# A change to a kernel

A Trainium2 kernel in Tile for eight cores. Each change is traced through the code before it is run; then its result is given, and at the end why.

## The inputs

From the reference program:

~~~python
kernel_name = 'mk_vit_tower_d1_tok_img768_r4_ec43dc'
~~~

The reference program's inputs, by name, type and shape, before any split over the cores:

~~~text
x: bfloat16 [128, 12, 224, 224]
L0_tok_channel_weights: bfloat16 [12, 192]
L0_attn_proj_w: bfloat16 [192, 192]
L0_attn_proj_b: bfloat16 [192]
L0_ffn_gate_weight: bfloat16 [8, 192]
L0_ffn_gate_bias: bfloat16 [8]
L0_ffn_w1: bfloat16 [8, 128, 192]
L0_ffn_w2: bfloat16 [8, 192, 128]
L0_ffn_w3: bfloat16 [8, 128, 192]
L0_ffn_sw1: bfloat16 [128, 192]
L0_ffn_sw2: bfloat16 [192, 128]
L0_ffn_sw3: bfloat16 [128, 192]
~~~

## The kernel

This version passes the check below. Parts that the changes do not touch are left out, as marked.

~~~python
import numpy as np
import concourse.tile as tile
import concourse.bass as bass
from concourse import mybir
from concourse.libnrt import PhysicalAddress, get_dma_mask_from_physical, logical_to_physical_core_id
A = mybir.AluOpType
F = mybir.ActivationFunctionType
AX = mybir.AxisListType
BF = mybir.dt.bfloat16
F32 = mybir.dt.float32
I32 = mybir.dt.int32
E = 8
D = 192
NK = 132
LN_EPS = 1e-5
UNITS = [4, 4, 4, 4]
def input_shard_spec():
    return {"x": (("core_a", "core_b", "hbm"), None, None, None)}
def _phys(arm, rank):
    return logical_to_physical_core_id(arm.logical - arm.logical % 8 + rank, arm.node_id_4, trn_type="TRN2")
def _constants():
    c = np.zeros((128, 288), np.float32)
    c[:, 0:128] = np.eye(128)
# ... lines 24 to 29 stand in the diff
    ci[:, 152:216] = np.tile(7 - np.arange(8), 8)
    ci[:, 216:248] = np.tile(3 - np.arange(4), 8)
    return c
def _selectors():
    c = np.zeros((128, 160), np.float32)
    for p in range(112):
        c[p, p // 8] = 1.0
    for p in range(12):
        for im in range(4):
            c[p, 32 + 32 * im + p] = 1.0
            c[p, 32 + 32 * im + 12 + p] = 1.0
    return c
def kernel(tc, ins, outs):
# ... lines 43 to 50 left out
    v, g, s_, te = nc.vector, nc.gpsimd, nc.scalar, nc.tensor
    NU = len(UNITS)
    start = [sum(UNITS[:i]) for i in range(NU)]
    with (
        tc.sbuf_pool(name="const", bufs=1) as cp,
        tc.sbuf_pool(name="xin", bufs=6) as xp,
        tc.sbuf_pool(name="work", bufs=2) as wp,
        tc.sbuf_pool(name="ffn", bufs=3) as fp,
        tc.psum_pool(name="pa", bufs=1) as pa,
        tc.psum_pool(name="pm", bufs=2) as pm,
        tc.psum_pool(name="pb", bufs=1) as pb_,
        tc.psum_pool(name="pf", bufs=4) as pf,
        tc.tile_pool(name="dr", bufs=1, space=bass.MemoryType.DRAM) as dp,
    ):
        def mm(o, l, r, start=True, stop=True, **kw):
            te.matmul(o, l, r, start=start, stop=stop, skip_group_check=True, **kw)
        def mtile(shape, dt=F32):
            return pm.tile(shape, dt, name="m", tag="m")
        xts = {}
        def load_x(u):
            for im in range(UNITS[u]):
                xt = xp.tile([128, 5760], BF, name="xt", tag="xt")[0:112, 0:5376].rearrange("p (c r j k) -> p c r j k", c=12, r=2, j=14)
                src = x[start[u] + im].rearrange("c (p r) w -> p c (r w)", r=2)
                nc.sync.dma_start(xt.rearrange("p c r j k -> p c (r j k)"), src)
                xts[u, im] = xt
        cst = cp.tile([128, 288], F32, name="cst")
        s_.dma_start(cst[:], nc.inline_tensor(_constants(), name="c_all")[:])
        sel = cp.tile([128, 160], BF, name="sel")
        g.dma_start(sel[:], nc.inline_tensor(_selectors(), name="c_sel")[:])
        cwt_ = cp.tile([12, D], BF, name="cwt_")
        s_.dma_start(cwt_[:], cw[:, :])
        gwr = cp.tile([8, D], BF, name="gwr")
        s_.dma_start(gwr[:], gw[:, :])
        pwA = cp.tile([128, D], BF, name="pwA")
        pwB = cp.tile([64, D], BF, name="pwB")
        s_.dma_start(pwA[:], pw[0:128, :])
        s_.dma_start(pwB[:], pw[128:192, :])
        load_x(0)
# ... lines 89 to 102 left out
        s_.dma_start(pbcol[:, 0:1], pb[0:128].unsqueeze(1))
        s_.dma_start(pbcol[0:64, 1:2], pb[128:192].unsqueeze(1))
        pbr = cp.tile([97, D], BF, name="pbr")
        s_.dma_start(pbr[96:97, :], pb[:].unsqueeze(0))
        gbb = cp.tile([98, E], BF, name="gbb")
        s_.dma_start(gbb[:], gb[:].unsqueeze(0).partition_broadcast(98))
        identf = cst[:, 0:128]
        negm, m0, onesv = cst[:, 128:129], cst[:, 129:130], cst[:, 148:152]
        codeE = cst[:, 152:216].bitcast(I32).rearrange("p (t e) -> p t e", e=8)
        codeG = cst[:, 216:248].bitcast(I32).rearrange("p (t e) -> p t e", e=4)
        ident = cp.tile([128, 128], BF, name="ident")
        v.tensor_copy(ident[:], identf)
        onesb = cp.tile([128, 1], BF, name="onesb")
        v.memset(onesb[:], 1.0)
        selE = cp.tile([8, E, 32], BF, name="selE")
        g.tensor_copy(selE[:], cst[0:8, 0:8].unsqueeze(2).to_broadcast([8, E, 32]))
        cwr = cp.tile([128, D], BF, name="cwr")
        cwcH = cp.tile([128, 256], BF, name="cwcH")
# ... lines 121 to 123 left out
        G1 = cp.tile([128, 4, E], BF, name="G1")
        G2 = cp.tile([128, 4, E], BF, name="G2")
        Lm = cp.tile([97, 64], BF, name="Lm")
        cTh = cp.tile([128, 2, 128], BF, name="cTh")
        cTl = cp.tile([128, 2, 128], BF, name="cTl")
        gwT = cp.tile([128, 2, E], BF, name="gwT")
        gwcT = cp.tile([128, 2, E], BF, name="gwcT")
        gbias = cp.tile([98, E], F32, name="gbias")
        def prep_a():
            t = mtile([128, D])
            mm(t[:], sel[0:12, 32:160], cwt_[:])
            v.tensor_copy(cwr[:], t[:])
            mu = cp.tile([128, 1], F32, name="mu")
            cwc = cp.tile([128, D], F32, name="cwc")
            v.tensor_reduce(mu[:], cwr[:], axis=AX.X, op=A.add)
            v.tensor_scalar(mu[:], mu[:], 1.0 / D, None, A.mult)
            v.tensor_scalar(cwc[:], cwr[:], mu[:, 0:1], None, A.subtract)
            v.tensor_copy(cwcH[:, 0:192], cwc[:])
            v.tensor_tensor(cwcL[:, 0:192], cwc[:], cwcH[:, 0:192], A.subtract)
            v.tensor_scalar(cwcL[:, 0:192], cwcL[:, 0:192], m0, None, A.mult)
            v.tensor_copy(cwcH[:, 192:256], cwcH[:, 128:192])
            v.tensor_copy(cwcL[:, 192:256], cwcL[:, 128:192])
            for a in range(3):
                v.tensor_copy(Lm[32 * a : 32 * a + 32, :], cwcH[32 * a : 32 * a + 32, a:192:3])
            v.memset(Lm[96:97, :], 1.0)
            t = mtile([128, 2, 128])
            te.transpose(t[:, 0, :], cwc[:, 0:128], identf)
            te.transpose(t[0:64, 1, :], cwc[:, 128:192], identf)
            te.transpose(t[64:128, 1, :], cwc[:, 128:192], identf)
            cTf = cp.tile([128, 2, 128], F32, name="cTf")
            v.tensor_copy(cTf[:], t[:])
            v.tensor_copy(cTh[:], cTf[:])
            v.tensor_tensor(cTl[:], cTf[:], cTh[:], A.subtract)
            t = mtile([128, 40])
# ... lines 158 to 162 left out
            v.tensor_scalar(C2[:], dif[:], m0, None, A.mult)
        def prep_g():
            gwf = cp.tile([8, 2, D], F32, name="gwf")
            mu = cp.tile([8, 1], F32, name="mug")
            v.tensor_copy(gwf[:, 0], gwr[:])
            v.tensor_reduce(mu[:], gwr[:], axis=AX.X, op=A.add)
            v.tensor_scalar(mu[:], mu[:], 1.0 / D, None, A.mult)
            v.tensor_scalar(gwf[:, 1], gwr[:], mu[:, 0:1], None, A.subtract)
            t = mtile([128, 2, 2, E])
            for k in range(2):
                te.transpose(t[:, k, 0, :], gwf[:, k, 0:128], identf[0:8, 0:8])
                te.transpose(t[0:64, k, 1, :], gwf[:, k, 128:192], identf[0:8, 0:8])
            for k, dst in enumerate((gwT, gwcT)):
                v.tensor_copy(dst[:, 0], t[:, k, 0])
                v.tensor_copy(dst[0:64, 1], t[0:64, k, 1])
            t = mtile([128, E])
            n = 0
            for c in (cTh, cTl):
                mm(t[:], c[:, 0, :], gwT[:, 0], start=(n == 0), stop=False)
                mm(t[:], c[0:64, 1, :], gwT[0:64, 1], start=False, stop=(n == 1))
                n += 1
            dif = cp.tile([128, E], F32, name="difg")
            Gh = cp.tile([128, E], BF, name="Gh")
            v.tensor_copy(Gh[:], t[:])
            v.tensor_tensor(dif[:], t[:], Gh[:], A.subtract)
            v.tensor_scalar(dif[:], dif[:], m0, None, A.mult)
            bm = cst[:, 132:148:4].unsqueeze(2).to_broadcast([128, 4, E])
            v.tensor_tensor(G1[:], Gh[:].unsqueeze(1).to_broadcast([128, 4, E]), bm, A.mult)
            v.tensor_tensor(G2[:], dif[:].unsqueeze(1).to_broadcast([128, 4, E]), bm, A.mult)
            gbmin = cp.tile([98, 1], F32, name="gbmin")
# ... lines 193 to 199 stand in the diff
                for half in range(2):
                    pr = slice(64 * half, 64 * half + 64)
                    te.transpose(t[pr, a * D : a * D + 128], pwA[:, a * 64 : a * 64 + 64], ident[:])
                    te.transpose(t[pr, a * D + 128 : a * D + 192], pwB[:, a * 64 : a * 64 + 64], ident[0:64, 0:64])
            v.tensor_copy(pwT[:, :, 256:448], t[:, 0:576].rearrange("p (a d) -> p a d", a=3))
            mu = cp.tile([128, 3], F32, name="mup")
            v.tensor_reduce(mu[:], pwT[:, :, 256:448], axis=AX.X, op=A.add)
            v.tensor_scalar(mu[:], mu[:], 1.0 / D, None, A.mult)
            v.tensor_tensor(pwT[:, :, 0:192], pwT[:, :, 256:448], mu[:].unsqueeze(2).to_broadcast([128, 3, 192]), A.subtract)
            v.tensor_copy(pwT[:, :, 192:256], pwT[:, :, 128:192])
            t = mtile([128, 4, E])
            for a in range(3):
                for half in range(2):
                    pr = slice(64 * half, 64 * half + 64)
                    mm(t[pr, a, :], pwA[:, a * 64 : a * 64 + 64], gwcT[:, 0], stop=False)
                    mm(t[pr, a, :], pwB[:, a * 64 : a * 64 + 64], gwcT[0:64, 1], start=False)
            mm(t[96:97, 3, :], pbcol[:, 0:1], gwcT[:, 0], stop=False, tile_position=(0, 96))
            mm(t[96:97, 3, :], pbcol[0:64, 1:2], gwcT[0:64, 1], start=False, tile_position=(0, 96))
            v.tensor_copy(pwT[:, :, 448:456], t[:, 0:3])
            row = cp.tile([97, 456], BF, name="row")
            r = slice(96, 97)
            mub = cp.tile([97, 1], F32, name="mub")
            v.tensor_reduce(mub[r, :], pbr[r, :], axis=AX.X, op=A.add)
            v.tensor_scalar(mub[r, :], mub[r, :], 1.0 / D, None, A.mult)
            v.tensor_scalar(row[r, 0:192], pbr[r, :], mub[r, 0:1], None, A.subtract)
            v.tensor_copy(row[r, 192:256], row[r, 128:192])
            v.tensor_copy(row[r, 256:448], pbr[r, :])
            v.tensor_copy(row[r, 448:456], t[r, 3])
            for bb in Bs:
# ... lines 229 to 242 stand in the diff
                    v.tensor_copy(dst, src)
                else:
                    s_.copy(dst, src)
            k = 0
            for e0 in range(0, 9, 4):
                n = min(4, 9 - e0)
                for raw, dst in ((w1r, w1A), (w3r, w3A)):
                    t = pf.tile([128, 1024], BF, name="ff", tag="ff")
                    for i in range(n):
                        te.transpose(t[:, i * 128 : i * 128 + 128], raw[:, e0 + i, 0:128], ident[:])
                    evac(k, dst[:, e0 : e0 + n].rearrange("p e d -> p (e d)"), t[:, 0 : n * 128])
                    k += 1
                t = pf.tile([128, 1024], BF, name="ff", tag="ff")
# ... lines 256 to 282 stand in the diff
        recvs = [dp.tile([8, n, 196, D], BF, name=f"recv{i}") for i, n in enumerate(UNITS)]
# ... lines 284 to 296 stand in the diff
            g.memset(x2[:], 0.0)
        def groups(u):
            U = UNITS[u]
# ... lines 300 to 306 stand in the diff
        def stage0(u):
            U, R, H, ims, rw = groups(u)
            xs = [xts.pop((u, im)) for im in ims]
            pt = pa.tile([128, 512], F32, name="pt", tag="pt")
            pre, P = pt[0:R, 0:168], pt[0:R, 168:364]
            for n in range(32):
                for im in ims:
                    mm(pt[rw[im], 0:168], sel[0:112, 0:32], xs[im][:, :, n % 2, :, n // 2], start=(n == 0), stop=(n == 31), tile_position=(0, 32 * im))
            X2 = X2s[u % 2]
            s_.copy(X2[0:R, :, 0:24].rearrange("p j (z c) -> p j z c", z=2), pre.rearrange("p (c j) -> p j c", j=14).unsqueeze(2).to_broadcast([R, 14, 2, 12]))
            Pv = pt[:, 168:364].rearrange("p (i j) -> p j i", j=14)
            for j in range(14):
                for im in ims:
                    mm(Pv[rw[im], j], X2[rw[im], j], identf[rw[im], 32 * im : 32 * im + 14], tile_position=(32 * im, 32 * im))
            hm = wp.tile([128, 196], BF, name="hm")
            st = wp.tile([128, 196], BF, name="st", bufs=3)
            Pf = wp.tile([128, 196], F32, name="Pf")
            s_.activation(hm[0:R], P, F.Copy, scale=negm[0:R])
# ... lines 325 to 370 stand in the diff
            hn = wp.tile([128, 196], BF, name="hn")
            s_.activation(hn[0:R], tN[0:R], F.Copy, scale=negm[0:R])
            v.tensor_tensor(Nst[0:R], tN[0:R], hn[0:R], A.add)
            cq = wp.tile([128, 64], F32, name="cq")
            qh = wp.tile([128, 64], BF, name="qh", bufs=3)
            ql = wp.tile([128, 64], BF, name="ql", bufs=3)
            v.tensor_tensor(cq[0:R], cqs[0:R], rT[0:R, 0, 0:64], A.mult)
            v.tensor_copy(qh[0:R], cq[0:R])
            v.tensor_tensor(ql[0:R], cq[0:R], qh[0:R], A.subtract)
            Ps = wp.tile([128, NK], BF, name="Ps", bufs=3)
            v.tensor_tensor(Ps[0:R], Pf[0:R, 64:196], rT[0:R, 1, 64:196], A.mult)
            mv = pb_.tile([66, 2, 128], BF, name="a2", tag="a2")
            for ch in range(2):
# ... lines 384 to 392 stand in the diff
            rw = [slice(32 * im, 32 * im + 32) for im in ims]
            q2 = [slice(64 * (im % 2), 64 * (im % 2) + 64) for im in ims]
            S = state[u]
            stq, st, Nst, qh, ql, Ps, vT, rs = (S[k] for k in ("stq", "st", "Nst", "qh", "ql", "Ps", "vT", "rs"))
            eb = wp.tile([128, H, NK], BF, name="eb")
            sm = wp.tile([128, H], F32, name="sm")
            for h in range(H):
                sc = mtile([128, NK])
                for im in (2 * h, 2 * h + 1):
                    kw = dict(tile_position=(32 * im, 64 * (im % 2)))
                    mm(sc[q2[im]], qh[rw[im], :], Nst[rw[im], 64:196], stop=False, **kw)
                    mm(sc[q2[im]], ql[rw[im], :], Nst[rw[im], 64:196], start=False, **kw)
                mx = wp.tile([128, 1], F32, name="mx")
                v.tensor_reduce(mx[:], sc[:], axis=AX.X, op=A.max, negate=True)
                th = wp.tile([128, NK], F32, name="th")
                dn = wp.tile([128, NK], F32, name="dn")
                s_.activation(th[:], sc[:], F.Tanh, bias=mx[:, 0:1])
# ... lines 410 to 416 stand in the diff
                for ch in range(2):
# ... lines 418 to 434 stand in the diff
                for o, c in ((b1, slice(0, 256)), (b2, slice(256, 456))):
                    for i2 in range(2):
                        for a in range(3):
# ... lines 438 to 444 stand in the diff
                mm(hq[:, X, :], cwcH[0:R, d], stq[0:R].rearrange("p i t -> p (i t)"), start=(X == 0), stop=False)
                mm(hq[:, X, :], cwcL[0:R, d], stq[0:R].rearrange("p i t -> p (i t)"), start=False, stop=False)
            for im in ims:
# ... lines 448 to 565 stand in the diff
                f3 = pf.tile([128, 2, 64 * U], F32, name="ff", tag="ff")
                for k in range(n):
# ... lines 568 to 598 stand in the diff
                    im = 2 * h + i2
# ... lines 600 to 606 stand in the diff
        with tc.collective(replica_groups=[list(range(8))], shared_outs=[r[:] for r in recvs], sems=NU) as cc:
            def parts(dst, u):
                n = UNITS[u]
                yield dst[:, 64:192].rearrange("n p d -> p n d"), outk[u][:]
                for i2 in range(2):
                    yield dst[i2:n:2, 0:64].rearrange("h t d -> t h d"), outq[u][64 * i2 : 64 * i2 + 64]
                for im in range(n):
                    yield dst[im, 192:196], outl[u][4 * im : 4 * im + 4]
            def exchange(u):
                if u < NU:
                    for d_, s__ in parts(out[start[u] : start[u] + UNITS[u]], u):
                        nc.sync.dma_start(d_, s__)
                for arm in tc.SwitchCoreId([POOL], n=256):
                    rank = arm.logical % 8
                    if rank == 0:
                        if u > 0:
                            k = u - 1
                            c0, n = start[k], UNITS[k]
                            tot = (3 + n) * sum(bin(get_dma_mask_from_physical(_phys(arm, r), arm.pa.phys)).count("1") for r in range(1, 8))
                            cc.wait_entry_barrier(synchronizes=[recvs[k][:]])
                            cc.wait_inc(cc.sems[k], tot, acquire=[recvs[k][:]])
                            nc.gpsimd.dma_start(
                                out.rearrange("(r b) t d -> r b (t d)", r=8)[1:8, c0 : c0 + n].rearrange("r b f -> r (b f)").rearrange("r (a f) -> a r f", a=16),
                                recvs[k][1:8].rearrange("r n t d -> r (n t d)").rearrange("r (a f) -> a r f", a=16),
                            )
                    elif u < NU:
                        pa_ = PhysicalAddress.from_phys(_phys(arm, 0), node_id=arm.node_id_4)
                        for d_, s__ in parts(recvs[u][rank], u):
                            cc.remote_dma(
                                d_, s__,
# ... lines 637 to 666 stand in the diff
~~~

## The check

Each version is built for the chip and then run in the instruction-level simulator with its race detector on. The run must end, and the outputs must be finite and agree with the reference within bounds. A version can fail by a data race, a semaphore race, a deadlock, NaN or inf, wrong values, a read of memory that it has not written, or a refusal by the build. The simulator fills memory that was never written with NaN and refuses most reads of bytes that still belong to an earlier tile. Tile gives a tile its slot at its first write; tiles of one tag take their slots in the order in which the code first writes them, while other ready work may be reordered; a deadlock over slots is found when the kernel is built.

## Change 1, to the kernel above

~~~diff
--- before.py
+++ after.py
@@ -24,6 +24,8 @@
     for p in range(128):
         c[p, 128] = -1.0 if 12 <= p % 32 < 24 else 0.0
         c[p, 129] = 1.0 if p % 32 < 12 else 0.0
+        c[p, 130 + p // 32 % 2] = 1.0
+        c[p, 250], c[p, 251] = -0.5, -2.0
         c[p, 132 + 4 * (p // 32) : 136 + 4 * (p // 32)] = 1.0
         c[p, 148 + p // 32] = 1.0 / D if p % 32 < 12 else 0.0
     ci = c.view(np.int32)
@@ -193,7 +195,7 @@
             v.tensor_reduce(gbmin[:], gbb[:], axis=AX.X, op=A.min)
             v.tensor_scalar(gbias[:], gbb[:], gbmin[:, 0:1], 1.0, A.subtract, A.add)
         pwT = cp.tile([128, 3, 456], BF, name="pwT")
-        Bs = [cp.tile([97, 4, 456], BF, name=f"Bs{i}") for i in range(3)]
+        Bs = [cp.tile([97, 4, 456], BF, name=f"Bs{i}") for i in range(2)]
         def prep_p():
             t = mtile([128, 1024], BF)
             for a in range(3):
@@ -229,14 +231,10 @@
                 s_.copy(bb[r, :, :], row[r, :].unsqueeze(1).to_broadcast([1, 4, 456]))
         w1A = cp.tile([128, 9, 128], BF, name="w1A")
         w3A = cp.tile([128, 9, 128], BF, name="w3A")
-        wB1 = cp.tile([128, 9, 128], BF, name="wB1")
-        wB3 = cp.tile([128, 9, 128], BF, name="wB3")
-        g.memset(wB1[64:128], 0.0)
-        g.memset(wB3[0:64], 0.0)
+        wB = cp.tile([128, 9, 128], BF, name="wB")
         w2T = cp.tile([128, 9, D], BF, name="w2T")
-        M1 = cp.tile([128, 9, 128], BF, name="M1")
-        M3 = cp.tile([128, 9, 128], BF, name="M3")
-        M3z = cp.tile([128, 4, 9, 128], BF, name="M3z")
+        M1z = cp.tile([128, 2, 9, 128], BF, name="M1z")
+        M3z = cp.tile([128, 2, 9, 128], BF, name="M3z")
         def prep_weights():
             def evac(k, dst, src):
                 if k % 2 == 0:
@@ -256,27 +254,26 @@
                 for i in range(n):
                     te.transpose(t[0:64, i * 128 : i * 128 + 128], w1r[:, e0 + i, 128:192], ident[:])
                     te.transpose(t[64:128, i * 128 : i * 128 + 128], w3r[:, e0 + i, 128:192], ident[:])
-                evac(0, wB1[0:64, e0 : e0 + n].rearrange("p e d -> p (e d)"), t[0:64, 0 : n * 128])
-                evac(1, wB3[64:128, e0 : e0 + n].rearrange("p e d -> p (e d)"), t[64:128, 0 : n * 128])
+                evac(k, wB[:, e0 : e0 + n].rearrange("p e d -> p (e d)"), t[:, 0 : n * 128])
+                k += 1
                 t = pf.tile([128, 1024], BF, name="ff", tag="ff")
                 for i in range(n):
                     te.transpose(t[:, i * D : i * D + 128], w2rA[:, e0 + i], ident[:])
                     te.transpose(t[:, i * D + 128 : i * D + 192], w2rB[:, e0 + i], ident[0:64, 0:64])
                 evac(k, w2T[:, e0 : e0 + n].rearrange("p e d -> p (e d)"), t[:, 0 : n * D])
                 k += 1
-                for wA, wB, half, dst in ((w1A, wB1, 0, M1), (w3A, wB3, 1, M3)):
+                for wA, half, dst in ((w1A, 0, M1z), (w3A, 1, M3z)):
                     pr = slice(64 * half, 64 * half + 64)
                     t = pf.tile([128, 512], F32, name="ff", tag="ff")
                     o = t[:, 0 : n * 128]
-                    ra = wA[:, e0 : e0 + n].rearrange("p e d -> p (e d)")
-                    rb = wB[pr, e0 : e0 + n].rearrange("p e d -> p (e d)")
-                    mm(o, cTh[:, 0, :], ra, stop=False)
-                    mm(o, cTh[pr, 1, :], rb, start=False)
+                    mm(o, cTh[:, 0, :], wA[:, e0 : e0 + n].rearrange("p e d -> p (e d)"), stop=False)
+                    mm(o, cTh[pr, 1, :], wB[pr, e0 : e0 + n].rearrange("p e d -> p (e d)"), start=False)
                     hm = wp.tile([128, 512], BF, name="hmw", bufs=1)
+                    M = wp.tile([128, 512], BF, name="Mw", bufs=1)
                     s_.activation(hm[:, 0 : n * 128], o, F.Copy, scale=negm)
-                    v.tensor_tensor(dst[:, e0 : e0 + n].rearrange("p e d -> p (e d)"), o, hm[:, 0 : n * 128], A.add)
-            for im in range(4):
-                s_.activation(M3z[:, im], M3[:], F.Copy, scale=cst[:, 132 + 4 * im : 133 + 4 * im])
+                    v.tensor_tensor(M[:, 0 : n * 128], o, hm[:, 0 : n * 128], A.add)
+                    for k2 in range(2):
+                        v.tensor_scalar(dst[:, k2, e0 : e0 + n].rearrange("p e d -> p (e d)"), M[:, 0 : n * 128], cst[:, 130 + k2 : 131 + k2], None, A.mult)
         Az = [cp.tile([128, 2, 2, 32], BF, name=f"Az{i}") for i in range(2)]
         for az in Az:
             g.memset(az[:], 0.0)
@@ -284,13 +281,6 @@
         outk = [cp.tile([128, n, D], BF, name=f"outk{i}") for i, n in enumerate(UNITS)]
         outq = [cp.tile([128, n // 2, D], BF, name=f"outq{i}") for i, n in enumerate(UNITS)]
         outl = [cp.tile([4 * n, D], BF, name=f"outl{i}") for i, n in enumerate(UNITS)]
-        def rsqrt(y, a, x_):
-            v.tensor_scalar(y.bitcast(I32), x_.bitcast(I32), 1, None, A.logical_shift_right)
-            v.tensor_scalar(y.bitcast(I32), y.bitcast(I32), -1, 0x5F376908, A.mult, A.add)
-            for c in (1.50087896, 1.50000057):
-                v.scalar_tensor_tensor(a, y, -0.5, y, A.mult, A.mult)
-                v.tensor_tensor(a, a, x_, A.mult)
-                v.scalar_tensor_tensor(y, a, c, y, A.add, A.mult)
         state = {}
         X2s = [cp.tile([128, 14, 32], F32, name=f"X2{i}") for i in range(2)]
         for x2 in X2s:
@@ -300,7 +290,7 @@
             return U, 32 * U, U // 2, range(U), [slice(32 * im, 32 * im + 32) for im in range(U)]
         def blocks(u, name, t, lo, hi, bufs=3):
             U, R, H, ims, rw = groups(u)
-            o = wp.tile([128, U, hi - lo], BF, name=name, bufs=bufs)
+            o = wp.tile([128, U, hi - lo], BF, name=name, bufs=2)
             bm = cst[0:R, 132 : 132 + 4 * U : 4].unsqueeze(2).to_broadcast([R, U, hi - lo])
             g.tensor_tensor(o[0:R], t[0:R, lo:hi].unsqueeze(1).to_broadcast([R, U, hi - lo]), bm, A.mult)
             return o
@@ -325,46 +315,82 @@
             s_.copy(Pf[0:R], P)
             v.tensor_tensor(st[0:R], P, hm[0:R], A.add)
             state[u] = dict(Pf=Pf, st=st)
+        def gate(u, name, LG, rsv, np_, n, out):
+            tl = lambda nm, w: wp.tile([np_, n, w], F32, name=nm + name)
+            bc = lambda m, k: m[:].unsqueeze(2).to_broadcast([np_, n, k])
+            g1, s, ks, t8 = (tl(nm, E) for nm in ("g1", "gs", "ks", "t8"))
+            kg, t4 = tl("kg", 4), tl("t4", 4)
+            m1, m2 = (wp.tile([np_, n], F32, name=nm + name) for nm in ("m1", "m2"))
+            v.tensor_tensor(g1[:], LG, rsv.unsqueeze(2).to_broadcast([np_, n, E]), A.mult)
+            s_.activation(g1[:], g1[:], F.Tanh, scale=0.5)
+            v.tensor_scalar(g1[:], g1[:], 0.5, 0.5, A.mult, A.add)
+            v.tensor_tensor(s[:], g1[:], gbias[0:np_].unsqueeze(1).to_broadcast([np_, n, E]), A.add)
+            sp = s[:].rearrange("p t (g k) -> p t g k", k=2)
+            v.tensor_tensor(kg[:], sp[:, :, :, 0], sp[:, :, :, 1], A.add)
+            v.scalar_tensor_tensor(kg[:].bitcast(I32), kg[:].bitcast(I32), -4, codeG[0:np_, 0:n], A.bitwise_and, A.bitwise_or)
+            v.scalar_tensor_tensor(ks[:].bitcast(I32), s[:].bitcast(I32), -8, codeE[0:np_, 0:n], A.bitwise_and, A.bitwise_or)
+            v.tensor_reduce(m1[:], kg[:], axis=AX.X, op=A.max)
+            v.tensor_tensor(t4[:], kg[:], bc(m1, 4), A.is_lt)
+            v.tensor_tensor(t4[:], t4[:], kg[:], A.mult)
+            v.tensor_reduce(m1[:], t4[:], axis=AX.X, op=A.max)
+            v.tensor_tensor(t4[:], kg[:], bc(m1, 4), A.is_ge)
+            v.tensor_tensor(
+                ks[:].rearrange("p t (g k) -> p t g k", k=2), ks[:].rearrange("p t (g k) -> p t g k", k=2),
+                t4[:].unsqueeze(3).to_broadcast([np_, n, 4, 2]), A.mult,
+            )
+            v.tensor_reduce(m2[:], ks[:], axis=AX.X, op=A.max)
+            v.tensor_tensor(t8[:], ks[:], bc(m2, E), A.is_lt)
+            v.tensor_tensor(t8[:], t8[:], ks[:], A.mult)
+            v.tensor_reduce(m2[:], t8[:], axis=AX.X, op=A.max)
+            v.tensor_tensor(t8[:], ks[:], bc(m2, E), A.is_ge)
+            v.tensor_tensor(t8[:], t8[:], g1[:], A.mult)
+            v.tensor_reduce(m2[:], t8[:], axis=AX.X, op=A.add)
+            v.tensor_scalar(m2[:], m2[:], 1e-6, None, A.add)
+            v.reciprocal(m2[:], m2[:])
+            v.tensor_tensor(out, t8[:], bc(m2, E), A.mult)
         def stage1(u):
             U, R, H, ims, rw = groups(u)
             S = state[u]
             Pf, st = S["Pf"], S["st"]
+            c0 = (0, 64, 130)
             ct = pb_.tile([128, 512], F32, name="a2", tag="a2")
-            CP, vt = ct[0:R, 0:196], ct[0:98, 400 : 400 + 2 * U]
+            CP, vt = ct[0:R, 0:196], ct[0:66, 400 : 400 + 3 * U]
             for im in ims:
                 mm(ct[rw[im], 0:196], C1[rw[im], :], st[rw[im], :], stop=False, tile_position=(32 * im, 32 * im))
                 mm(ct[rw[im], 0:196], C2[rw[im], :], st[rw[im], :], start=False, tile_position=(32 * im, 32 * im))
             cqs = wp.tile([128, 64], F32, name="cqs")
-            S["stq"] = blocks(u, "stq", st, 0, 64)
-            yield
             T = wp.tile([128, 196], F32, name="T")
             v.tensor_tensor(T[0:R], Pf[0:R], CP, A.mult)
             s_.activation(cqs[0:R], CP[:, 0:64], F.Copy, scale=0.125)
+            for t in range(3):
+                mm(vt[:, t * U : t * U + U], T[0:R, c0[t] : c0[t] + 66], onesv[0:R, 0:U])
+            rs = wp.tile([66, 2, 3 * U], F32, name="rs", bufs=3)
+            var = wp.tile([66, 2 * U], F32, name="var")
+            t1 = wp.tile([66, 2 * U], F32, name="t1")
+            kk = slice(U, 3 * U)
+            ve = wp.tile([66, 3 * U], F32, name="ve")
+            mh = lambda n: cst[0:66, 250:251].to_broadcast([66, n])
+            v.tensor_scalar(ve[:], vt, LN_EPS, None, A.add)
+            v.tensor_copy(var[:], vt[:, kk])
+            g.tensor_tensor(rs[:, 0], ve[:], mh(3 * U), A.pow)
+            g.tensor_scalar(t1[:], rs[:, 0, kk], 1.0, None, A.add)
+            g.tensor_tensor(t1[:], t1[:], cst[0:66, 251:252].to_broadcast([66, 2 * U]), A.pow)
+            g.tensor_scalar(t1[:], t1[:], LN_EPS, None, A.mult)
+            g.tensor_tensor(t1[:], t1[:], var[:], A.add)
+            g.tensor_tensor(rs[:, 1, kk], t1[:], mh(2 * U), A.pow)
+            S["stq"] = blocks(u, "stq", st, 0, 64)
+            RB = wp.tile([66, 5 * U, 32], F32, name="RB", bufs=1)
+            s_.copy(RB[:, 0 : 3 * U], rs[:, 0].unsqueeze(2).to_broadcast([66, 3 * U, 32]))
+            v.tensor_copy(RB[:, 3 * U : 5 * U], rs[:, 1, kk].unsqueeze(2).to_broadcast([66, 2 * U, 32]))
+            rT = pb_.tile([128, 2, 196], F32, name="a2", tag="a2")
+            for k, (w, t) in enumerate(((0, 0), (0, 1), (0, 2), (1, 1), (1, 2))):
+                n = 66 if t else 64
+                mm(rT[0:R, w, c0[t] : c0[t] + n], RB[:, k * U : k * U + U].rearrange("p i c -> p (i c)"), identf[0:66, 0:n])
+            lt = mtile([66, 2 * U, E])
             for t in range(2):
-                mm(vt[:, t * U : t * U + U], T[0:R, t * 98 : t * 98 + 98], onesv[0:R, 0:U])
-            yield
-            rs = wp.tile([98, 2, 2 * U], F32, name="rs", bufs=3)
-            ve = wp.tile([98, 2 * U], F32, name="ve")
-            a = wp.tile([98, 2 * U], F32, name="na")
-            t1 = wp.tile([98, 2 * U], F32, name="t1")
-            var = wp.tile([98, 2 * U], F32, name="var")
-            v.tensor_copy(var[:], vt)
-            v.tensor_scalar(ve[:], var[:], LN_EPS, None, A.add)
-            rsqrt(rs[:, 0], a[:], ve[:])
-            v.tensor_scalar(t1[:], rs[:, 0], 1.0, None, A.add)
-            v.tensor_tensor(a[:], t1[:], t1[:], A.mult)
-            v.tensor_tensor(ve[:], var[:], a[:], A.mult)
-            v.tensor_scalar(ve[:], ve[:], LN_EPS, None, A.add)
-            rsqrt(rs[:, 1], a[:], ve[:])
-            v.tensor_tensor(rs[:, 1], rs[:, 1], t1[:], A.mult)
-            RB = wp.tile([98, 2, 2 * U, 32], F32, name="RB", bufs=1)
-            s_.copy(RB[:, 0], rs[:, 0].unsqueeze(2).to_broadcast([98, 2 * U, 32]))
-            v.tensor_copy(RB[:, 1], rs[:, 1].unsqueeze(2).to_broadcast([98, 2 * U, 32]))
-            rT = pb_.tile([128, 2, 196], F32, name="a2", tag="a2")
-            for w in range(2):
-                for t in range(2):
-                    mm(rT[0:R, w, t * 98 : t * 98 + 98], RB[:, w, t * U : t * U + U].rearrange("p i c -> p (i c)"), identf[0:98, 0:98])
-            yield
+                k = slice(t * U, t * U + U)
+                mm(lt[:, k], st[0:R, c0[t + 1] : c0[t + 1] + 66], G1[0:R, 0:U], start=(t == 0), stop=False)
+                mm(lt[:, k], st[0:R, c0[t + 1] : c0[t + 1] + 66], G2[0:R, 0:U], start=False)
             tN = wp.tile([128, 196], F32, name="tN")
             v.tensor_tensor(tN[0:R], Pf[0:R], rT[0:R, 0], A.mult)
             Nst = wp.tile([128, 196], BF, name="Nst", bufs=3)
@@ -384,9 +410,28 @@
                 te.transpose(mv[:, ch, 0:R], Nst[0:R, 64 + 66 * ch : 130 + 66 * ch], ident[0:R, 0:R])
             vT = wp.tile([66, 2, 128], BF, name="vT", bufs=3)
             s_.copy(vT[:, :, 0:R], mv[:, :, 0:R])
-            yield
             S.update(Nst=Nst, qh=qh, ql=ql, Ps=Ps, vT=vT, rs=rs)
-            S["Psz"] = blocks(u, "Psz", Ps, 0, NK)
+            cwt = wp.tile([66, 2 * U, E], F32, name="cwt")
+            gate(u, "k", lt[:], rs[:, 1, kk], 66, 2 * U, cwt[:])
+            CWB = wp.tile([66, 2, E, U, 32], BF, name="CWB", bufs=1)
+            for ch in range(2):
+                src = cwt[:, ch * U : ch * U + U].rearrange("p i e -> p e i").unsqueeze(3).to_broadcast([66, E, U, 32])
+                if ch == 0:
+                    s_.copy(CWB[:, ch], src)
+                else:
+                    v.tensor_copy(CWB[:, ch], src)
+            Pe = wp.tile([128, E, NK], BF, name="Pe")
+            for e0, n in ((0, 2), (2, 3), (5, 3)):
+                mk = mtile([128, 3, NK])
+                for j in range(n):
+                    for ch in range(2):
+                        mm(mk[0:R, j, 66 * ch : 66 * ch + 66], CWB[:, ch, e0 + j].rearrange("p i c -> p (i c)"), ident[0:66, 0:66])
+                v.tensor_tensor(Pe[0:R, e0 : e0 + n], mk[0:R, 0:n], Ps[0:R].unsqueeze(1).to_broadcast([R, n, NK]), A.mult)
+            S["Pe"] = Pe
+            S["stk"] = blocks(u, "stk", st, 64, 192)
+            S["Nsk"] = blocks(u, "Nsk", Nst, 64, 192)
+            S["stz"] = blocks(u, "stz", st, 192, 196)
+            S["Nsz"] = blocks(u, "Nsz", Nst, 192, 196)
         def stage2(u):
             U, R, H = UNITS[u], 32 * UNITS[u], UNITS[u] // 2
             ims = range(U)
@@ -410,7 +455,6 @@
                 v.tensor_scalar(dn[:], th[:], -1.0, 1.0, A.mult, A.add)
                 v.reciprocal(dn[:], dn[:])
                 v.scalar_tensor_tensor(eb[:, h], th[:], 1.0, dn[:], A.add, A.mult, accum_out=sm[:, h : h + 1])
-                yield
             v.reciprocal(sm[:], sm[:])
             me = mtile([66, H, 2, 128], BF)
             for h in range(H):
@@ -418,17 +462,15 @@
                     te.transpose(me[:, h, ch], eb[:, h, 66 * ch : 66 * ch + 66], ident[:])
             eT = wp.tile([66, H, 2, 128], BF, name="eT", bufs=1)
             s_.copy(eT[:], me[:])
-            yield
             ap = mtile([128, H, 32])
             for im in ims:
                 for ch in range(2):
                     mm(ap[q2[im], im // 2], eT[:, im // 2, ch, q2[im]], vT[:, ch, rw[im]], start=(ch == 0), stop=(ch == 1), tile_position=(0, 64 * (im % 2)))
-            yield
             An = Az[u % 2]
             for i2 in range(2):
                 pr = slice(64 * i2, 64 * i2 + 64)
                 v.tensor_tensor(An[pr, 0:H, i2], ap[pr], sm[pr].unsqueeze(2).to_broadcast([64, H, 32]), A.mult)
-            B = Bs[u % 3]
+            B = Bs[u % 2]
             for h in range(H):
                 b1 = mtile([96, 2, 256])
                 b2 = mtile([96, 2, 200])
@@ -438,7 +480,6 @@
                             mm(o[32 * a : 32 * a + 32, i2], An[:, h, i2], pwT[:, a, c], tile_position=(0, 32 * a))
                 s_.copy(B[0:96, 2 * h : 2 * h + 2, 0:256], b1[:])
                 v.tensor_copy(B[0:96, 2 * h : 2 * h + 2, 256:456], b2[:])
-                yield
             hq = mtile([128, 2, 64 * U])
             for X in range(2):
                 d = slice(128 * X, 128 * X + 128)
@@ -448,118 +489,78 @@
                 c = slice(64 * im, 64 * im + 64)
                 for X in range(2):
                     mm(hq[:, X, c], B[0:97, im, 128 * X : 128 * X + 128], Lm[:], start=False)
-            yield
             sq = wp.tile([128, 2, 64 * U], BF, name="sq", bufs=1)
             s_.activation(sq[:], hq[:], F.Square)
             lt = mtile([128, 512])
-            LG, vq, rqT = lt[0:98, 0 : 16 * U].rearrange("p (k e) -> p k e", e=E), lt[0:64, 64 : 64 + U], lt[:, 128 : 128 + 64 * U]
-            for t in (1, 0):
-                k = slice(t * U, t * U + U)
-                mm(LG[:, k], st[0:R, t * 98 : t * 98 + 98], G1[0:R, 0:U], start=(t == 1), stop=False)
-                mm(LG[:, k], st[0:R, t * 98 : t * 98 + 98], G2[0:R, 0:U], start=False)
-            mm(LG[0:64, 0:U], Lm[:], B[0:97, 0:U, 448:456], start=False)
+            LG, vq, rqT = lt[0:64, 0 : 8 * U].rearrange("p (k e) -> p k e", e=E), lt[0:64, 64 : 64 + U], lt[:, 128 : 128 + 64 * U]
+            mm(LG, st[0:R, 0:64], G1[0:R, 0:U], stop=False)
+            mm(LG, st[0:R, 0:64], G2[0:R, 0:U], start=False, stop=False)
+            mm(LG, Lm[:], B[0:97, 0:U, 448:456], start=False)
             for im in ims:
                 c = slice(64 * im, 64 * im + 64)
                 mm(vq[:, im : im + 1], sq[:, 0, c], onesb[:], start=False, stop=False)
                 mm(vq[:, im : im + 1], sq[0:64, 1, c], onesb[0:64], start=False)
-            yield
             vv = wp.tile([64, U], F32, name="vv")
-            aq = wp.tile([64, U], F32, name="aq")
             v.tensor_scalar(vv[:], vq, 1.0 / D, LN_EPS, A.mult, A.add)
-            rsqrt(rs[0:64, 1, 0:U], aq[:], vv[:])
+            g.tensor_tensor(rs[0:64, 1, 0:U], vv[:], cst[0:64, 250:251].to_broadcast([64, U]), A.pow)
             for im in ims:
                 mm(rqT[:, 64 * im : 64 * im + 64], rs[0:64, 1, im : im + 1].to_broadcast([64, 128]), identf[0:64, 0:64], start=False)
-            yield
             rqs = wp.tile([128, 64 * U], F32, name="rqs")
             s_.copy(rqs[:], rqT)
             nq = wp.tile([128, 2, 64 * U], BF, name="nq")
             v.tensor_tensor(nq[:], hq[:], rqs[:].unsqueeze(1).to_broadcast([128, 2, 64 * U]), A.mult)
-            T2 = 2 * U
-            g1 = wp.tile([98, T2, E], F32, name="g1")
-            v.tensor_tensor(g1[:], LG, rs[:, 1].unsqueeze(2).to_broadcast([98, T2, E]), A.mult)
-            s_.activation(g1[:], g1[:], F.Tanh, scale=0.5)
-            v.tensor_scalar(g1[:], g1[:], 0.5, 0.5, A.mult, A.add)
-            s = wp.tile([98, T2, E], F32, name="gs")
-            v.tensor_tensor(s[:], g1[:], gbias[:].unsqueeze(1).to_broadcast([98, T2, E]), A.add)
-            sp = s[:].rearrange("p t (g k) -> p t g k", k=2)
-            kg = wp.tile([98, T2, 4], F32, name="kg")
-            t4 = wp.tile([98, T2, 4], F32, name="t4")
-            m1 = wp.tile([98, T2], F32, name="m1")
-            v.tensor_tensor(kg[:], sp[:, :, :, 0], sp[:, :, :, 1], A.add)
-            v.scalar_tensor_tensor(kg[:].bitcast(I32), kg[:].bitcast(I32), -4, codeG[0:98, 0:T2], A.bitwise_and, A.bitwise_or)
-            bc = lambda m, n: m[:].unsqueeze(2).to_broadcast([98, T2, n])
-            v.tensor_reduce(m1[:], kg[:], axis=AX.X, op=A.max)
-            v.tensor_tensor(t4[:], kg[:], bc(m1, 4), A.is_lt)
-            v.tensor_tensor(t4[:], t4[:], kg[:], A.mult)
-            v.tensor_reduce(m1[:], t4[:], axis=AX.X, op=A.max)
-            v.tensor_tensor(t4[:], kg[:], bc(m1, 4), A.is_ge)
-            ks = wp.tile([98, T2, E], F32, name="ks")
-            t8 = wp.tile([98, T2, E], F32, name="t8")
-            m2 = wp.tile([98, T2], F32, name="m2")
-            v.scalar_tensor_tensor(ks[:].bitcast(I32), s[:].bitcast(I32), -8, codeE[0:98, 0:T2], A.bitwise_and, A.bitwise_or)
-            v.tensor_tensor(
-                ks[:].rearrange("p t (g k) -> p t g k", k=2), ks[:].rearrange("p t (g k) -> p t g k", k=2),
-                t4[:].unsqueeze(3).to_broadcast([98, T2, 4, 2]), A.mult,
-            )
-            v.tensor_reduce(m2[:], ks[:], axis=AX.X, op=A.max)
-            v.tensor_tensor(t8[:], ks[:], bc(m2, E), A.is_lt)
-            v.tensor_tensor(t8[:], t8[:], ks[:], A.mult)
-            v.tensor_reduce(m2[:], t8[:], axis=AX.X, op=A.max)
-            v.tensor_tensor(t8[:], ks[:], bc(m2, E), A.is_ge)
-            v.tensor_tensor(t8[:], t8[:], g1[:], A.mult)
-            v.tensor_reduce(m2[:], t8[:], axis=AX.X, op=A.add)
-            v.tensor_scalar(m2[:], m2[:], 1e-6, None, A.add)
-            v.reciprocal(m2[:], m2[:])
-            cwt = wp.tile([98, T2, E], BF, name="cwt")
-            v.tensor_tensor(cwt[:], t8[:], bc(m2, E), A.mult)
-            yield
-            mc = mtile([E, U, 196], BF)
+            cwt = wp.tile([64, U, E], BF, name="cwtq")
+            gate(u, "q", LG, rs[0:64, 1, 0:U], 64, U, cwt[:])
+            mc = mtile([E, U, 64], BF)
             for im in ims:
-                for t in range(2):
-                    te.transpose(mc[:, im, t * 98 : t * 98 + 98], cwt[:, t * U + im], ident[0:98, 0:98])
-            cT = wp.tile([E, U, 196], BF, name="cT", bufs=1)
+                te.transpose(mc[:, im], cwt[:, im], ident[0:64, 0:64])
+            cT = wp.tile([E, U, 64], BF, name="cT", bufs=1)
             s_.copy(cT[:], mc[:])
-            yield
             dQ = dp.tile([E, U, 64], BF, name="dQ", tag="dQ", bufs=2)
-            nc.sync.dma_start(dQ[:], cT[:, :, 0:64])
+            nc.sync.dma_start(dQ[:], cT[:])
             cwQ = wp.tile([128, E, 64 * U], BF, name="cwQ")
             nc.sync.dma_start(cwQ[:].rearrange("p e t -> p (e t)"), dQ[:].rearrange("e i t -> (e i t)").unsqueeze(0).partition_broadcast(128))
-            Pe = wp.tile([128, E, NK], BF, name="Pe")
-            for e0, n in ((0, 2), (2, 3), (5, 3)):
-                mk = mtile([128, 3, NK])
-                for j in range(n):
-                    for im in ims:
-                        mm(mk[rw[im], j], selE[:, e0 + j], cT[:, im, 64:196], tile_position=(0, 32 * im))
-                v.tensor_tensor(Pe[0:R, e0 : e0 + n], mk[0:R, 0:n], Ps[0:R].unsqueeze(1).to_broadcast([R, n, NK]), A.mult)
-                yield
-            S.update(B=B, nq=nq, cwQ=cwQ, Pe=Pe)
-            S["stk"] = blocks(u, "stk", st, 64, 192, 2)
-            S["Nsk"] = blocks(u, "Nsk", Nst, 64, 192, 2)
-            S["stz"] = blocks(u, "stz", st, 192, 196, 2)
-            S["Nsz"] = blocks(u, "Nsz", Nst, 192, 196, 2)
-        def stage3(u):
-            U, R, H = UNITS[u], 32 * UNITS[u], UNITS[u] // 2
-            ims = range(U)
-            rw = [slice(32 * im, 32 * im + 32) for im in ims]
-            S = state.pop(u)
-            stq, stk, stz, Nsk, Nsz, Ps, Psz, B, nq, cwQ, Pe = (S[k] for k in ("stq", "stk", "stz", "Nsk", "Nsz", "Ps", "Psz", "B", "nq", "cwQ", "Pe"))
+            S.update(B=B, nq=nq, cwQ=cwQ)
+        def stage3k(u):
+            U, R, H, ims, rw = groups(u)
+            S = state[u]
+            stk, stz, Nsk, Nsz, Ps, Pe = (S[k] for k in ("stk", "stz", "Nsk", "Nsz", "Ps", "Pe"))
             gk = wp.tile([128, 9 * U, NK], BF, name="gk", bufs=1)
             gv = gk[:].rearrange("p (e i) t -> p e i t", i=U)
             for e0 in range(0, 9, 3):
-                for im in ims:
-                    r = rw[im]
-                    f1 = pf.tile([128, 3, NK], F32, name="ff", tag="ff")
-                    f3 = pf.tile([128, 3, NK], F32, name="ff", tag="ff")
+                for k in range(2):
+                    f = {(w, h): pf.tile([128, 3, NK], F32, name="ff", tag="ff") for w in (1, 3) for h in range(H)}
                     for j in range(3):
                         e = e0 + j
-                        mm(f1[:, j], M1[0:R, e], Psz[0:R, im])
-                        mm(f3[:, j], M3z[0:R, im, e], Ps[0:R] if e == 0 else Pe[0:R, e - 1])
-                    sl = fp.tile([128, 3, NK], BF, name="sl")
-                    s_.activation(sl[:], f1[:], F.Silu)
-                    v.tensor_tensor(gv[:, e0 : e0 + 3, im], f3[:], sl[:], A.mult)
-                    yield
+                        for w, M in ((1, M1z), (3, M3z)):
+                            for h in range(H):
+                                r = slice(64 * h, 64 * h + 64)
+                                mm(f[w, h][:, j], M[r, k, e], Pe[r, e - 1] if w == 3 and e else Ps[r])
+                    for h in range(H):
+                        sl = fp.tile([128, 3, NK], BF, name="sl")
+                        s_.activation(sl[:], f[1, h][:], F.Silu)
+                        v.tensor_tensor(gv[:, e0 : e0 + 3, 2 * h + k], f[3, h][:], sl[:], A.mult)
             gl = wp.tile([128, 9 * U, 4], BF, name="gl", bufs=1)
             g.tensor_copy(gl[:], gk[:, :, 128:132])
+            for h in range(H):
+                y = pf.tile([128, 2, D], F32, name="ff", tag="ff")
+                for i2 in range(2):
+                    im = 2 * h + i2
+                    mm(y[:, i2], stk[0:R, im], cwr[0:R, :], start=(i2 == 0), stop=False)
+                    mm(y[:, i2], Nsk[0:R, im], cwcH[0:R, 0:192], start=False, stop=False)
+                    for e in range(9):
+                        mm(y[:, i2], gk[:, e * U + im, 0:128], w2T[:, e], start=False, stop=(e == 8))
+                s_.copy(outk[u][:, 2 * h : 2 * h + 2], y[:])
+            yl = pf.tile([4 * U, D], F32, name="ff", tag="ff")
+            mm(yl[:], stz[0:R].rearrange("p i t -> p (i t)"), cwr[0:R, :], stop=False)
+            mm(yl[:], Nsz[0:R].rearrange("p i t -> p (i t)"), cwcH[0:R, 0:192], start=False, stop=False)
+            for e in range(9):
+                mm(yl[:], gl[:, e * U : e * U + U].rearrange("p i t -> p (i t)"), w2T[:, e], start=False, stop=(e == 8))
+            s_.copy(outl[u][:], yl[:])
+        def stage3q(u):
+            U, R, H, ims, rw = groups(u)
+            S = state.pop(u)
+            stq, B, nq, cwQ = (S[k] for k in ("stq", "B", "nq", "cwQ"))
             gq = wp.tile([128, 9, 64 * U], BF, name="gq", bufs=1)
             for e0, n in ((0, 1), (1, 2), (3, 2), (5, 2), (7, 2)):
                 f1 = pf.tile([128, 2, 64 * U], F32, name="ff", tag="ff")
@@ -568,31 +569,13 @@
                     mm(f1[:, k], w1A[:, e0 + k], nq[:, 0], start=(k == 0), stop=False)
                     mm(f3[:, k], w3A[:, e0 + k], nq[:, 0], start=(k == 0), stop=False)
                 for k in range(n):
-                    mm(f1[:, k], wB1[:, e0 + k], nq[:, 1], start=False)
-                    mm(f3[:, k], wB3[:, e0 + k], nq[:, 1], start=False)
+                    mm(f1[:, k], wB[0:64, e0 + k], nq[0:64, 1], start=False)
+                    mm(f3[:, k], wB[64:128, e0 + k], nq[64:128, 1], start=False)
                 sl = fp.tile([128, 2, 64 * U], BF, name="slq")
                 s_.activation(sl[:, 0:n], f1[:, 0:n], F.Silu)
                 v.tensor_tensor(gq[:, e0 : e0 + n], f3[:, 0:n], sl[:, 0:n], A.mult)
                 if e0:
                     g.tensor_tensor(gq[:, e0 : e0 + n], gq[:, e0 : e0 + n], cwQ[:, e0 - 1 : e0 - 1 + n], A.mult)
-                yield
-            for h in range(H):
-                y = pf.tile([128, 2, D], F32, name="ff", tag="ff")
-                for i2 in range(2):
-                    im = 2 * h + i2
-                    mm(y[:, i2], stk[0:R, im], cwr[0:R, :], start=(i2 == 0), stop=False)
-                    mm(y[:, i2], Nsk[0:R, im], cwcH[0:R, 0:192], start=False, stop=False)
-                    for e in range(9):
-                        mm(y[:, i2], gk[:, e * U + im, 0:128], w2T[:, e], start=False, stop=(e == 8))
-                    yield
-                s_.copy(outk[u][:, 2 * h : 2 * h + 2], y[:])
-            yl = pf.tile([4 * U, D], F32, name="ff", tag="ff")
-            mm(yl[:], stz[0:R].rearrange("p i t -> p (i t)"), cwr[0:R, :], stop=False)
-            mm(yl[:], Nsz[0:R].rearrange("p i t -> p (i t)"), cwcH[0:R, 0:192], start=False, stop=False)
-            for e in range(9):
-                mm(yl[:], gl[:, e * U : e * U + U].rearrange("p i t -> p (i t)"), w2T[:, e], start=False, stop=(e == 8))
-            s_.copy(outl[u][:], yl[:])
-            yield
             y = pf.tile([128, H, D], F32, name="ff", tag="ff")
             for h in range(H):
                 for i2 in range(2):
@@ -600,7 +583,6 @@
                     pr = slice(64 * i2, 64 * i2 + 64)
                     mm(y[pr, h], stq[0:R, im], cwr[0:R, :], start=(h == 0), stop=False, tile_position=(0, 64 * i2))
                     mm(y[pr, h], Lm[:], B[0:97, im, 256:448], start=False, stop=False, tile_position=(0, 64 * i2))
-                yield
                 for e in range(9):
                     mm(y[:, h], gq[:, e, 128 * h : 128 * h + 128], w2T[:, e], start=False, stop=(e == 8))
             s_.copy(outq[u][:], y[:])
@@ -637,30 +619,28 @@
                                 remote_sem=cc.sems[u], pid=pa_.pnc, routing_id=pa_.rid,
                                 dma_engine_mask=get_dma_mask_from_physical(arm.pa.phys, _phys(arm, 0)),
                             )
-            def run(gen):
-                for _ in gen:
-                    pass
             prep_a()
             prep_g()
             prep_p()
-            def chain(u):
+            def keys(u):
                 stage0(u)
                 if u + 2 < NU:
                     load_x(u + 2)
-                run(stage1(u))
-                run(stage2(u))
+                stage1(u)
             load_x(1)
-            stage0(0)
-            load_x(2)
-            run(stage1(0))
+            keys(0)
             prep_weights()
-            run(stage2(0))
-            chain(1)
-            chain(2)
-            run(stage3(0))
+            stage2(0)
+            keys(1)
+            stage2(1)
+            stage3k(0)
+            stage3q(0)
             exchange(0)
-            chain(3)
             for u in range(1, NU):
-                run(stage3(u))
+                if u + 1 < NU:
+                    keys(u + 1)
+                    stage2(u + 1)
+                stage3k(u)
+                stage3q(u)
                 exchange(u)
             exchange(NU)
~~~

### Trace

**1. The hunks, in order.**
- Constants: columns 130, 131 (parity masks), 250 and 251 (-0.5, -2.0).
- `Bs`: three tiles become two, indexed `u % 2`.
- Weights: `wB1`/`wB3` merge into `wB`; `M1`, `M3` and the four-copy `M3z` become `M1z`, `M3z` of [128, 2, 9, 128], with a new scratch tile `Mw`.
- `rsqrt` is removed; `blocks` uses `bufs=2`.
- `gate` becomes a function with per-name work tiles.
- `stage1`: three 66-token windows, `A.pow` on GpSimd, `RB` of 5U blocks, and the key gate and `Pe` move here (new `lt`, `mk`, tag "m").
- `stage2`: `LG` shrinks from 98 to 64 partitions, and `vq`, `rqT` share its bank.
- `stage3` splits into `stage3k` and `stage3q`; the schedule is reordered and the generators go.

**2. Constants.** Column 130 + p//32%2 gives 1 to images of that parity. The existing writes take 132..147, 148..151, 152..215 and 216..247, so 130, 131, 250 and 251 are not overwritten in a row of 288.

**3. Rotation of the buffers.** The order is keys(0), stage2(0), keys(1), stage2(1), stage3k(0), stage3q(0), then keys(2), stage2(2), stage3k(1), stage3q(1). `Bs[0]` is written again in stage2(2), after its last reader in stage3q(0). `stq`, `stk`, `Nsk`, `stz`, `Nsz` and `Pe` have two slots; the third tile is first written in keys(2), after unit 0's readers. For u = 3 the slots of unit 1 were read in the trip u = 1. Two slots suffice.

**4. Weights.** Does `wB` have every byte? `w1r` is transposed into `t[0:64]` and `w3r` into `t[64:128]`, and evac copies all 128 partitions for e0 = 0, 4, 8 (n = 4, 4, 1). `Mw` is written by the add of `o` and `hm`, then masked into both `k2` halves. In stage3q the K=64 products use `wB[0:64]` with `nq[0:64, 1]` into `f1` and `wB[64:128]` with `nq[64:128, 1]` into `f3`. The two row halves write different PSUM tiles, so the row-tile collision is not met.

**5. stage1 statistics.** Windows c0 = 0, 64, 130 each span 66 tokens. With U = 4, `vt` is columns 400..411 of `ct`, inside 512. `ve` and `var` are copied to SBUF by VectorE before GpSimd touches them, so GpSimd reads no PSUM. `rs[:, 0]` is filled for 12 columns and `rs[:, 1, kk]` for columns 4..11. The algebra: (var + eps·(1+r)^-2)^-0.5 equals (1+r)/sqrt(var(1+r)^2+eps), the former result. Whether the builder takes `pow` on GpSimd is not stated in the printed lines.

**6. `RB` and `rT`.** Blocks 0..2 hold rs0 for three windows, 3 and 4 hold rs1 for windows 1 and 2. The five matmuls fill `rT[.,0]` columns 0..63, 64..129, 130..195 and `rT[.,1]` columns 64..195. Readers take `rT[.,0]` and `rT[0:R, 1, 64:196]`. The unwritten part `rT[.,1,0:64]` has no reader.

**7. Key gate.** `lt` in stage1 starts with `start=(t == 0)` over 66 partitions, clearing quadrants 0..2; the t = 1 products cover the same quadrants at columns 32..63, where bits are clear. `gate` receives 66 × 8 × 8; `codeE` has 8 × 8 and `codeG` 8 × 4 entries, so n = 8 fits. `CWB[:, ch, e]` times `ident[0:66, 0:66]` gives row 32i+c the weight of image i. `mk` columns 0..131 are all written before the multiply into `Pe`.

**8. stage3k.** For each `k`, four `ff` tiles are first written in the order (1,0), (1,1), (3,0), (3,1); `pf` has four. Rows 0:64 go to h = 0 tiles and 64:128 to h = 1 tiles, in separate banks. Masked `M1z[r, k, e]` picks image 2h + k, and `gv[..., 2 * h + k]` receives it. First trip e0 = 0 uses `Ps` for e = 0; the last, e0 = 6, uses `Pe[r, 5..7]`. Slots free after Silu and the product; no cycle appears.

**9. The `LG` bank in stage2.** Which matmul clears the written bits for `rqT`? The lines are
`mm(LG, st[0:R, 0:64], G1[0:R, 0:U], stop=False)`, then `vq` with `start=False`, then
`mm(rqT[:, 64 * im : 64 * im + 64], rs[0:64, 1, im : im + 1].to_broadcast([64, 128]), identf[0:64, 0:64], start=False)`.
`LG` is `lt[0:64, ...]`. `rqT` is `lt[:, 128 : 128 + 64 * U]`, 128 partitions. Page "PSUM — Partial Sum Buffer" of the Trainium skill says that a first matmul clears the bits of the whole bank only in the 32-partition quadrants it writes. With 64 output partitions that is quadrants 0 and 1. The removed code's first product wrote 98 partitions, which touch all four. Nothing now clears quadrants 2 and 3 for this tile.

For `vq` (64 partitions) the clear is enough. For `rqT`, partitions 64..127 take whatever bits the slot's earlier tiles left.

**10. What those bits are.** The tag "m" tiles, in first-write order after stage1, are `sc`, `sc`, `me`, `ap`, then `b1`, `b2`, `b1`, `b2`, `hq`, `lt`. `hq` stays live until `nq` is formed, so `lt` takes the other of the two slots, whose last user was a `b1` or a `b2`. In alternation from the start of the unit it is `b2`.

`b2` is [96, 2, 200], written by `mm(o[32 * a : 32 * a + 32, i2], ...)` with the default start. In quadrant 2 (a = 2) the i2 = 0 product sets columns 0..199, then the i2 = 1 product clears the bank's bits and sets 200..399. Nothing clears them later. `rqT` covers columns 128..383 with U = 4. Columns 128..199 overwrite; columns 200..383 on partitions 64..95 add the inverse deviation onto the data of `b2`. Were `b1` the earlier user, columns 256..511 would be set, and 256..383 would be hit.

Quadrant 3 is not written by `b1` or `b2`. In this alternation the previous user there is `ap`, at columns 0..63, outside `rqT`, so partitions 96..127 come out right.

**11. Consequence.** `s_.copy(rqs[:], rqT)` copies those sums, and `nq` multiplies `hq` by them. For u = 0, tokens from column 72 on (part of image 1 and all of images 2 and 3) are scaled wrongly in partitions 64..95. `nq[:, 0]` enters every query expert product, and `nq[64:128, 1]` enters `f3`. `gq` and then `outq` carry the error in every unit, on every core. The stale values are finite attention projections, so no NaN is produced. All PE writes follow in order and Tile waits for the slot's readers, so no race arises.

**12. Weighing.** The uncleared quadrants 2 and 3 under `rqT` are met in stage2(0) on every schedule, because `hq` forces `lt` into a bank of `b1`/`b2`. The forecast is finite but wrong query outputs. A simulator that counts accumulation as a read of an earlier tile's bytes would report it as such, which is the second possibility. A build refusal over `pow` ranks third, with nothing printed to support it.

Verdict before the run: it gives wrong values (chance of passing: 9 in 100).

### Result

The version read memory that it had not written, or went out of bounds.

~~~text
concourse.bass_interp.WorkerFailure: Worker process crashed during simulation: 1 (exit code 1), 2 (exit code 1), 3 (exit code 1), 4 (exit code 1), 5 (exit code 1), 6 (exit code 1), 7 (exit code 1), 8 (exit code 1)
Worker 1 raised RuntimeError: Attempt to read data for psum tensor m_881 (id: 43) accessed memory that's potentially conflicting with
- m_851 (line 70, id: 41)
(The other workers' errors are in this exception's `raised`, and on stderr.)
~~~

## Trying a fix

Steps 9 and 10 found this fault. Counting PSUM tiles in code order up to `stage2(0)` makes `lt` the 43rd and the second `b2` the 41st, matching `m_881` (id 43) and `m_851` (id 41, line 70). The first `LG` product must again clear all four quadrants.

~~~diff
--- before.py
+++ after.py
@@ -494,5 +494,5 @@
             lt = mtile([128, 512])
             LG, vq, rqT = lt[0:64, 0 : 8 * U].rearrange("p (k e) -> p k e", e=E), lt[0:64, 64 : 64 + U], lt[:, 128 : 128 + 64 * U]
-            mm(LG, st[0:R, 0:64], G1[0:R, 0:U], stop=False)
+            mm(lt[:, 0 : 8 * U].rearrange("p (k e) -> p k e", e=E), st[0:R, 0:128], G1[0:R, 0:U], stop=False)
             mm(LG, st[0:R, 0:64], G2[0:R, 0:U], start=False, stop=False)
             mm(LG, Lm[:], B[0:97, 0:U, 448:456], start=False)
~~~

The first product into `lt` now has 128 output partitions, so the bits of the whole bank are clear before `rqT` and its products overwrite. Rows 0 to 63 of `LG` keep their values; rows 64 to 127 get unread numbers in columns 0 to 31, below column 128. No tile or space is added. The other printed `start=False` groups begin over all their quadrants. The risk is a later fault in `stage3k`, `stage3q` or the numbers, which this crash hid. Chance of passing: 82 in 100.

The patched version was refused by the build.

~~~text
(Matmult: I-231)Source Kernel "test_kernel:timed_kernel"File "kernel.py",line 154 [INTERNAL_ERROR] [NCC_IBIR151] PSUM partition on transpose matrix multiplication outputs must be 0, got partition 64 instead! - Please open a support ticket at https:/issues/new. You may also be able to obtain more information using the 'XLA_IR_DEBUG' and 'XLA_HLO_DEBUG' environment variables.
~~~

### A second try, on top of the first

The run shows no memory error of the first try: the build now refuses something else, and no result of the later stages is seen. Counting the changed file, where `mtile` returns at line 70, line 154 is `te.transpose(t[64:128, 1, :], cwc[:, 128:192], identf)` in `prep_a`. Its output starts at partition 64, and the message wants 0. Change 1 left that line alone, so why the version before it was accepted cannot be told from the printed lines. Two other places transpose into partitions 64 to 127: the `half` loop of `prep_p` and the `w3r` line of `prep_weights`. A repair can put the same numbers there without transpose mode. A plain product with the identity does that, since `prep_p` already runs such products at `t[pr, a, :]`. Its output must be fp32, so the two bf16 tiles become fp32 and `prep_p` takes one per `a`.

~~~diff
--- before.py
+++ after.py
@@ -152,5 +152,5 @@
             te.transpose(t[:, 0, :], cwc[:, 0:128], identf)
             te.transpose(t[0:64, 1, :], cwc[:, 128:192], identf)
-            te.transpose(t[64:128, 1, :], cwc[:, 128:192], identf)
+            mm(t[64:128, 1, :], cwc[:, 128:192], identf)
             cTf = cp.tile([128, 2, 128], F32, name="cTf")
             v.tensor_copy(cTf[:], t[:])
@@ -198,11 +198,11 @@
         Bs = [cp.tile([97, 4, 456], BF, name=f"Bs{i}") for i in range(2)]
         def prep_p():
-            t = mtile([128, 1024], BF)
             for a in range(3):
+                t = mtile([128, D])
                 for half in range(2):
                     pr = slice(64 * half, 64 * half + 64)
-                    te.transpose(t[pr, a * D : a * D + 128], pwA[:, a * 64 : a * 64 + 64], ident[:])
-                    te.transpose(t[pr, a * D + 128 : a * D + 192], pwB[:, a * 64 : a * 64 + 64], ident[0:64, 0:64])
-            v.tensor_copy(pwT[:, :, 256:448], t[:, 0:576].rearrange("p (a d) -> p a d", a=3))
+                    mm(t[pr, 0:128], pwA[:, a * 64 : a * 64 + 64], ident[:])
+                    mm(t[pr, 128:192], pwB[:, a * 64 : a * 64 + 64], ident[0:64, 0:64])
+                v.tensor_copy(pwT[:, a, 256:448], t[:])
             mu = cp.tile([128, 3], F32, name="mup")
             v.tensor_reduce(mu[:], pwT[:, :, 256:448], axis=AX.X, op=A.add)
@@ -251,8 +251,8 @@
                     evac(k, dst[:, e0 : e0 + n].rearrange("p e d -> p (e d)"), t[:, 0 : n * 128])
                     k += 1
-                t = pf.tile([128, 1024], BF, name="ff", tag="ff")
+                t = pf.tile([128, 512], F32, name="ff", tag="ff")
                 for i in range(n):
-                    te.transpose(t[0:64, i * 128 : i * 128 + 128], w1r[:, e0 + i, 128:192], ident[:])
-                    te.transpose(t[64:128, i * 128 : i * 128 + 128], w3r[:, e0 + i, 128:192], ident[:])
+                    mm(t[0:64, i * 128 : i * 128 + 128], w1r[:, e0 + i, 128:192], ident[:])
+                    mm(t[64:128, i * 128 : i * 128 + 128], w3r[:, e0 + i, 128:192], ident[:])
                 evac(k, wB[:, e0 : e0 + n].rearrange("p e d -> p (e d)"), t[:, 0 : n * 128])
                 k += 1
~~~

No printed transpose then writes from partition 64. The bf16 products with the identity are exact, four experts fill 512 fp32 columns, one bank, and each `prep_p` tile is freed by its copy. The fp32 product in `prep_a` may round differently, far below the bounds. The risks are a transpose in a left-out line, another refusal by the build that this one hid, and wrong numbers in the later stages, which no message has yet covered. Chance of passing: 66 in 100.

The patched version passed the check.

The run confirms that the two patches together end both refusals; the patched version was not run on a chip. The widened product cures the read fault and keeps change 1 whole. It is not the only place: a starting product for `im` 0 of `rqT` would clear the same quadrants, so "must again" is too strong. Nor are all bits of the bank clear before `rqT`: the `LG` and `vq` products set bits again, but in columns that `rqT` does not write. The three hunks against transposes at partition 64 were not tested singly, so the need for each is not proven. `prep_p` now takes three fp32 "m" tiles in place of its one bf16 tile.

## Why change 1 failed

The deciding rule is on the PSUM page of the Trainium skill: a first matmul clears written bits only in the 32-partition quadrants it writes, and a later one adds where a bit is still set. The removed first product, 98 partitions wide, had protected these lines. On a chip, by that page, the stale values would be added silently and `rqs` would be wrong (not run).

The second refusal is the build's own: its message asks that the output of a transpose in PSUM start at partition 0. The transpose it names stood in the accepted kernel too, and the printed lines do not show why it was refused only now, so they do not show that every such transpose is refused.

The trace in hindsight. Steps 9 and 10 reached the cause, and a recount confirms their numbers: 98 partitions touch four quadrants, 64 touch two, and columns 200 to 383 on partitions 64..95 are stale.

Step 12 went wrong. It ranked "finite but wrong query outputs" first and set aside "A simulator that counts accumulation as a read of an earlier tile's bytes" as the second possibility. The stated check refuses most reads of bytes that still belong to an earlier tile. An add onto a set bit needs the old value, so the refusal comes at the `rqT` product, before any output is compared.

The third-ranked doubt, `pow` on GpSimd, is no fault: those lines stand unchanged in the patched version. A build refusal did come after the first try, but it named a transpose that change 1 had not touched.

To carry over. When the first matmul on a shared PSUM tile is narrowed, count the 32-partition quadrants it still clears against those that every later `start=False` product on that tile writes. In this simulator an add onto an earlier tile's bytes is refused as a read, before wrong values can be compared.
